# A change to a kernel

A Trainium2 kernel in raw Bass for eight cores. Each change is traced through the code before it is run; then its result is given, and at the end why.

## The inputs

From the reference program:

~~~python
kernel_name = 'mk_seq_postln_d1_jaxref_1024_6e1247'
def setup_inputs(seed: int = 0):
    np.random.seed(seed)
    _w = jnp.asarray
    def _L0_attn_setup():
        import jax, jax.numpy as jnp
        import numpy as np
        B, L, D = (4, 2048, 1024)
        S = 4096
        DV = 1024
        key = jax.random.key(seed)
        k1, k2, k3 = jax.random.split(key, 3)
        return {'inputs': jax.random.normal(k1, (B, L, D), dtype=jnp.float32), 'key_param_tokens': jax.random.normal(k2, (S, D), dtype=jnp.float32), 'value_param_tokens': jax.random.normal(k3, (S, DV), dtype=jnp.float32)}
    _L0_attn_in = _L0_attn_setup()
    def _L0_ffn_setup():
        import jax, jax.numpy as jnp
        import numpy as np
        B, S, D_MODEL, D_HIDDEN = (4, 2048, 1024, 4096)
        def act_quant(x):
            scale = 127.0 / jnp.clip(jnp.max(jnp.abs(x), axis=-1, keepdims=True), 1e-05)
            return jnp.clip(jnp.round(x * scale), -128, 127) / scale
        def weight_quant(w):
            scale = 1.0 / jnp.clip(jnp.mean(jnp.abs(w)), 1e-05)
            return jnp.clip(jnp.round(w * scale), -1, 1) / scale
        def bit_linear(x, w):
            xq = x + jax.lax.stop_gradient(act_quant(x) - x)
            wq = w + jax.lax.stop_gradient(weight_quant(w) - w)
            return jnp.einsum('bsd,hd->bsh', xq, wq)
        def depthwise_conv1d(x_bcl, w, b):
            y = jax.lax.conv_general_dilated(x_bcl, w, window_strides=(1,), padding=[(1, 1)], dimension_numbers=('NCH', 'OIH', 'NCH'), feature_group_count=x_bcl.shape[1])
            return y + b[None, :, None]
        key = jax.random.key(seed)
        ks = jax.random.split(key, 5)
        lim1 = 1.0 / np.sqrt(D_MODEL)
        lim2 = 1.0 / np.sqrt(D_HIDDEN)
        limc = 1.0 / np.sqrt(3.0)
        return {'x': jax.random.normal(ks[0], (B, S, D_MODEL), dtype=jnp.float32), 'w1': jax.random.uniform(ks[1], (D_HIDDEN, D_MODEL), jnp.float32, -lim1, lim1), 'conv_w': jax.random.uniform(ks[2], (D_HIDDEN, 1, 3), jnp.float32, -limc, limc), 'conv_b': jax.random.uniform(ks[3], (D_HIDDEN,), jnp.float32, -limc, limc), 'w2': jax.random.uniform(ks[4], (D_MODEL, D_HIDDEN), jnp.float32, -lim2, lim2)}
    _L0_ffn_in = _L0_ffn_setup()
    _d = {
        "L0_attn_inputs": _L0_attn_in["inputs"],
        "L0_attn_key_param_tokens": _L0_attn_in["key_param_tokens"],
        "L0_attn_value_param_tokens": _L0_attn_in["value_param_tokens"],
        "L0_ffn_w1": _L0_ffn_in["w1"],
        "L0_ffn_conv_w": _L0_ffn_in["conv_w"],
        "L0_ffn_conv_b": _L0_ffn_in["conv_b"],
        "L0_ffn_w2": _L0_ffn_in["w2"],
    }
    _x0 = _d["L0_attn_inputs"]
    _d["L0_attn_inputs"] = jax.random.normal(jax.random.fold_in(jax.random.key(seed), 1), (16, 2048, 1024), dtype=_x0.dtype)
    del _x0
    return _d
~~~

## The kernel

This version passes the check below. Parts that the changes do not touch are left out, as marked.

~~~python
import contextlib
import numpy as np
import concourse.bass as bass
import concourse.mybir as mybir
from concourse.ap import AP
from concourse.bass_utils import run_bass_kernel_spmd
F32 = mybir.dt.float32
BF16 = mybir.dt.bfloat16
I32 = mybir.dt.int32
I16 = mybir.dt.int16
I8 = mybir.dt.int8
F8 = mybir.dt.float8e4
# ... lines 13 to 17 left out
def W(*items):
    out = []
    for it in items:
        if it is None:
            continue
        if isinstance(it, tuple) and it and all(
                sub is None or isinstance(sub, tuple) for sub in it):
            for sub in it:
                if sub is not None and sub[1] > 0:
                    out.append(sub)
            continue
        s, v = it
        if v > 0:
            out.append((s, v))
    return tuple(out)
TRUNCATE_AT = None
class Sched:
# ... lines 35 to 43 left out
    def cur(self, sem):
        return (sem, self.cnt.get(sem, 0))
# ... lines 46 to 56 left out
    def barrier(self):
        f = W(*[(s, v) for s, v in self.cnt.items()])
        for e in ENGINES:
            self.streams[e].append((f, None, None, self.seq))
        self.seq += 1
# ... lines 62 to 85 left out
def build_core(D=1024, S=4096, H=4096, L=2048, Bc=2):
    TA = 512
    T = Bc * L
    d8, s32, h32 = D // 128, S // 128, H // 128
    nA = T // TA
    nT = TA // 128
    nW = T // TA
    nWq = L // TA
    sqrtS = float(np.float32(np.sqrt(S)))
    ndh = max(1, D // 512)
    dw = D // ndh
    nbn = max(1, D // 512)
    UW = 512
    NWT = 4
    nKc, nVc = 16, 16
    kc_w = S // nKc
# ... lines 102 to 106 left out
    xT_in = nc.dram_tensor("xT", [nA, 128, d8 * TA], F32, kind="ExternalInput").ap()
    kT_in = nc.dram_tensor("kT", [nKc, 128, d8 * kc_w], F32, kind="ExternalInput").ap()
    v_in = nc.dram_tensor("v", [128, s32 * D], F32, kind="ExternalInput").ap()
    w1T_in = nc.dram_tensor("w1T", [D, H], F32, kind="ExternalInput").ap()
    w2T_in = nc.dram_tensor("w2T", [H, D], F32, kind="ExternalInput").ap()
    cwb_in = nc.dram_tensor("cwb", [H, 4], F32, kind="ExternalInput").ap()
    out_hbm = nc.dram_tensor("out", [T, D], F32, kind="ExternalOutput").ap()
    y_sc = nc.dram_tensor("y_sc", [T, D], F32, kind="Internal").ap()
    yqT_sc = nc.dram_tensor("yqT_sc", [D, T], BF16, kind="Internal").ap()
    w1T_sc = nc.dram_tensor("w1T_sc", [D, H], F8, kind="Internal").ap()
# ... lines 117 to 123 stand in the diff
                 + [f"qs{i}" for i in range(2)] + [f"ql{i}" for i in range(2)]
                 + [f"qo{i}" for i in range(2)])
    sems = {s: outer.enter_context(nc.semaphore(s)) for s in sem_names}
    sc = Sched()
    O = sc.op
    pA = outer.enter_context(nc.psum_tensor("pA", [128, 2048], F32))
    pB = outer.enter_context(nc.psum_tensor("pB", [128, 1536], F32))
    pC = pB[:, 1024:1536]
    pDf = outer.enter_context(nc.psum_tensor("pD", [128, 512], F32))
    pD = pDf.bitcast(BF16)
    identb = sbuf("identb", [128, 128], BF16)
    identf = sbuf("identf", [128, 128], F32)
    ones_c = sbuf("ones_c", [128, 1], F32)
    ones_sq = sbuf("ones_sq", [128, 128], F32)
    ry_all = sbuf("ry_all", [128, T // 128], F32)
    R1 = sbuf("R1", [128, 16384], F32)
    R2 = sbuf("R2", [128, 16384], F32)
    R3 = sbuf("R3", [128, 8192], F32)
    mhalf = sbuf("mhalf", [128, 4], F32)
    cwb_sb = sbuf("cwb_sb", [128, h32 * 4], F32)
    wtot = sbuf("wtot", [128, 2], F32)
    wsc = sbuf("wsc", [128, 2], F32)
    mwv = sbuf("mwv", [128, 2], F32)
    m2s_col = sbuf("m2s_col", [128, 1], F32)
    def ident_init(g, buf):
# ... lines 149 to 182 stand in the diff
            W(last["xT"]), "qxT", 16)
    last = {k: None for k in ("xT", "mm1", "pC", "pD", "acc", "rl2", "y", "yqT", "ry", "mm2")}
    pA_free = [None] * 4
    pB_free = [None] * 2
    sq_free = [None] * 2
# ... lines 188 to 193 stand in the diff
        k_ok.append(O("gpsimd", lambda g, c=c: g.dma_start(
            out=KT[:, d8 * kc_w * c:d8 * kc_w * (c + 1)], in_=kT_in[c]),
            (), f"qk{c}", 16))
    O("gpsimd", lambda g: g.memset(identb[:], 0.0), (), "gp")
    O("gpsimd", lambda g: ident_init(g, identb), W(sc.cur("gp")), "gp")
    O("gpsimd", lambda g: g.memset(identf[:], 0.0), (), "gp")
    O("gpsimd", lambda g: ident_init(g, identf), W(sc.cur("gp")), "gp")
    for buf, val in ((ones_c, 1.0), (ones_sq, 1.0), (mhalf, -0.5)):
        O("gpsimd", lambda g, b=buf, v=val: g.memset(b[:], v), (), "gp")
    consts_ok = sc.cur("gp")
# ... lines 204 to 211 left out
    cwb_ok = sc.cur("qc")
# ... lines 213 to 221 left out
    wst = {"ld": 0, "n": 0, "free": [None] * NWT, "qfree": [None] * 2, "scale_ok": None}
    w_ld = {}
    def issue_wload():
# ... lines 225 to 228 left out
        src, _, r, cc, _ = units[u % nU]
# ... lines 230 to 265 left out
    def tern_unit(u):
        b, qb = u % NWT, u % 2
        _, dst, r, cc, col = units[u - nU]
# ... lines 269 to 279 left out
    means = list(range(nU))
    terns = list(range(nU, 2 * nU))
    def wstep(n, on_act=False):
        for _ in range(n):
            if means:
                mean_unit(means.pop(0), on_act)
                if not means:
                    mean_finalize()
            elif terns:
                tern_unit(terns.pop(0))
    def emit_yq(n, q_ok):
        b = n % 2
        for j in range(d8):
            O("tensor", lambda t, j=j, b=b: t.transpose(
                pD[:, 128 * j:128 * (j + 1)],
                yqb[b][:, 128 * j:128 * (j + 1)], identb[:]),
                W(q_ok, last["pD"], consts_ok) if j == 0 else (),
                "pe" if j == d8 - 1 else None)
        yqb_free[b] = sc.cur("pe")
        O("vector", lambda v, b=b: v.tensor_copy(yqT_sb[:], pD[:]),
          W(sc.cur("pe"), yqTs_free[0]), "ve")
        last["pD"] = sc.cur("ve")
        yqTs_free[0] = O("gpsimd", lambda s, n=n, b=b: s.dma_start(
# ... lines 303 to 309 stand in the diff
    for _ in range(NWT):
        issue_wload()
    def kcol(ss, j):
        return d8 * kc_w * (128 * ss // kc_w) + kc_w * j + (128 * ss) % kc_w
    pend_yq = []
    later = []
    def ln1(n, tt, zb, ps, banks, mm_ok, rl2_ok):
        t = {}
        def evac():
# ... lines 319 to 329 left out
        def aggr():
# ... lines 331 to 333 left out
            t["mv"] = sc.cur("ve")
            t["rstd"] = O("gpsimd", lambda g: g.tensor_tensor(
                rstd[:], ve1[:], mhalf[:, 0:1], ALU.pow),
                W(sc.cur("ve"), consts_ok), "gp")
        def norm():
            O("vector", lambda v: v.tensor_scalar(
                z[zb][:], z[zb][:], mv[:, 0:1], rstd[:], ALU.subtract, ALU.mult),
                W(t["rstd"], t["z"], t["mv"]), "ve")
            t["y"] = sc.cur("ve")
# ... lines 343 to 348 stand in the diff
        def scales():
            O("vector", lambda v: v.tensor_scalar(am[:, 0:1], am[:, 0:1], 1e-5, None, ALU.max),
              W(sc.cur("ve")), "ve")
            am_ok = sc.cur("ve")
            O("vector", lambda v: v.reciprocal(am[:, 1:2], am[:, 0:1]), W(am_ok), "ve")
            O("vector", lambda v: v.tensor_scalar(
                ry_all[:, n:n + 1], am[:, 0:1], 1.0 / 127.0, None, ALU.mult),
                W(am_ok), "ve")
            O("vector", lambda v: v.tensor_scalar(am[:, 1:2], am[:, 1:2], 127.0, None, ALU.mult),
# ... lines 358 to 374 left out
    def row_norms():
        for c in range(nT):
            O("tensor", lambda t, c=c: t.matmul(
                pC[:, c:c + 1], acc[:, 128 * c:128 * (c + 1)], ones_c[:],
                start=True, stop=True),
                W(acc_ok, last["pC"], consts_ok) if c == 0 else (),
                "pe" if c == nT - 1 else None)
        last["acc"] = sc.cur("pe")
        O("vector", lambda v: v.tensor_scalar(
            rl2a[:], pC[:, 0:nT], 1.0 / S, None, ALU.mult),
            W(sc.cur("pe"), last["rl2"]), "ve")
        last["pC"] = sc.cur("ve")
        last["rl2"] = O("gpsimd", lambda g: g.tensor_tensor(
# ... lines 388 to 644 stand in the diff
        hb, cb2 = c % 3, c % 3
        O("scalar", lambda s: s.activation(
            ca[cb2][:], htr[hb][:, 0:TA], AF.Identity,
            scale=cwb_sb[:, 4 * c:4 * c + 1], bias=cwb_sb[:, 4 * c + 3:4 * c + 4]),
            W(D1_tok[c], cwb_ok, ca_free[cb2]), "ac")
        a1 = sc.cur("ac")
        if all_vector(c):
            return a1, a1
        O("scalar", lambda s: s.activation(
# ... lines 654 to 662 left out
    def add_taps(c, a1, a2):
        hb, cb2 = c % 3, c % 3
# ... lines 665 to 676 left out
        htr_free[hb] = (d2, a2)
# ... lines 678 to 684 left out
    silu_tok = {}
    def silu(w, c0, nc_):
        edge = hc[:].rearrange("p (c t e) -> p c t e", e=2, t=TA)[
            :, c0 // 2:(c0 + nc_) // 2, 0:TA:TA - 1, :]
        eng, sem = ("vector", "ve") if all_vector(c0 + nc_ - 1) else ("gpsimd", "gp")
        e_ok = O(eng, lambda g: g.tensor_tensor(
            edge, corr_w[:, w, c0 // 2:(c0 + nc_) // 2, :, :], edge, ALU.add),
            W(add_tok[c0 + nc_ - 2], add_tok[c0 + nc_ - 1], hl_ok[c0 + nc_ - 1]), sem)
        silu_tok[c0 + nc_] = O("scalar", lambda s: s.activation(
            hc[:, TA * c0:TA * (c0 + nc_)], hc[:, TA * c0:TA * (c0 + nc_)], AF.Silu),
            W(e_ok), "ac")
    def part_max(c0, nc_, t0, t1, dst):
# ... lines 697 to 703 stand in the diff
    def finals_b(w, red_ok):
# ... lines 705 to 716 stand in the diff
        O("vector", lambda v: v.reciprocal(s24[:], am4[:]), W(am_ok), "ve")
# ... lines 718 to 730 stand in the diff
        hw = TA // 2
        o = hw * half
        src = hcp[:, NG // 2 * g:NG // 2 * (g + 1), :, o:o + hw]
        dst = hq[:].rearrange("p (c t) -> p c t", c=h32)[:, NG * g:NG * (g + 1), o:o + hw]
        O("vector", lambda v, k=k, src=src, o=o: v.tensor_tensor(
            qi[k][:].rearrange("p (c e t) -> p c e t", c=NG // 2, e=2), src,
            pDf[:, o:o + hw].unsqueeze(1).unsqueeze(1).to_broadcast([128, NG // 2, 2, hw]),
            ALU.mult),
            W(s2_ok[w], qi_free[k]), "ve")
        d5 = sc.cur("ve")
# ... lines 741 to 747 stand in the diff
        hq_ok[(w, half, g)] = qi_free[k]
    due = []
    def mm4(w, tt, k):
        pr = tt % 2
        half = tt // 2
        for h in range(ndh):
            O("tensor", lambda t, k=k, h=h, tt=tt, pr=pr: t.matmul(
                pA[:, 1024 * pr + 512 * h:1024 * pr + 512 * (h + 1)],
# ... lines 756 to 763 stand in the diff
                fr[f"hq{half}"] = sc.cur("pe")
            due.extend(ln2(w, tt, sc.cur("pe")))
    def ln2(w, tt, mm_ok):
        n = nT * w + tt
        pr, yb = tt % 2, n % 2
        t = {}
        def evac():
# ... lines 771 to 777 stand in the diff
                O("vector", lambda v, bb=bb: v.bn_stats(
                    bst[:, 6 * bb:6 * (bb + 1)], yw[yb][:, 512 * bb:512 * (bb + 1)]),
                    W(ev), "ve")
        def aggr():
            O("vector", lambda v: v.bn_aggr(mvb[:], bst[:]), W(sc.cur("ve")), "ve")
            t["mv"] = sc.cur("ve")
            O("vector", lambda v: v.tensor_scalar(veb[:], mvb[:, 1:2], 1e-5, None, ALU.add),
              W(t["mv"]), "ve")
            t["rs"] = O("gpsimd", lambda g: g.tensor_tensor(
                rsb[:], veb[:], mhalf[:, 0:1], ALU.pow), W(sc.cur("ve"), fr["rsb"]), "gp")
        def norm():
# ... lines 789 to 796 left out
                out=out_hbm[128 * n:128 * (n + 1), :], in_=yw[yb][:]), W(o_ok), f"qo{yb}", 16)
            if n + 2 < nW * nT:
                load_y(n + 2)
        return [evac, stats, aggr, norm]
    def step_due(n=1):
        for _ in range(n):
            if due:
                due.pop(0)()
    def take(mm, n):
# ... lines 806 to 811 stand in the diff
        if w + 1 == nW:
            take(mm, 8)
            for g in halves:
                quant(w, 1, g)
                take(mm, 8)
                step_due()
            while mm:
                take(mm, 8)
                step_due()
# ... lines 821 to 831 stand in the diff
            m3(w1, c)
            if len(prev) == 2:
                add_taps(*prev.pop(0))
# ... lines 835 to 853 stand in the diff
        add_taps(*prev.pop(0))
        silu(w1, 30, 2)
        if w1 + 1 < nW:
            load_window(w1 + 1)
        step_due()
        part_max(24, 4, 0, TA, pm)
        join_max()
        take(mm, 20)
# ... lines 862 to 868 left out
        d_ok = finals_b(w1, max_ok)
# ... lines 870 to 892 left out
def kernel(L0_attn_inputs, L0_attn_key_param_tokens, L0_attn_value_param_tokens,
# ... lines 894 to 897 left out
    w1 = np.asarray(L0_ffn_w1, dtype=np.float32)
    w2 = np.asarray(L0_ffn_w2, dtype=np.float32)
    S, D = k.shape
# ... lines 901 to 908 left out
    B, L, D = x.shape
# ... lines 910 to 925 left out
~~~

## The check

Each version is built for the chip and then run in the instruction-level simulator with its race detector on. The run must end, and the outputs must be finite and agree with the reference within bounds. A version can fail by a data race, a semaphore race, a deadlock, NaN or inf, wrong values, a read of memory that it has not written, or a refusal by the build. The simulator fills memory that was never written with NaN and refuses most reads of bytes that still belong to an earlier tile.

## Change 1, to the kernel above

~~~diff
--- before.py
+++ after.py
@@ -117,7 +117,7 @@
     w2T_sc = nc.dram_tensor("w2T_sc", [H, D], F8, kind="Internal").ap()
     outer = contextlib.ExitStack()
     sbuf = lambda name, shape, dt=F32: outer.enter_context(nc.sbuf_tensor(name, shape, dt))
-    sem_names = (["pe", "ve", "ac", "gp", "qc", "qxT", "qw1", "qw2", "qt", "qh"]
+    sem_names = (["pe", "ve", "ac", "gp", "qc", "qxT", "qw1", "qw1b", "qw2", "qt", "qh"]
                  + [f"qk{i}" for i in range(nKc)] + [f"qv{i}" for i in range(nVc)]
                  + [f"qx{i}" for i in range(3)] + [f"qy{i}" for i in range(3)]
                  + [f"qq{i}" for i in range(2)] + [f"qg{i}" for i in range(NWT)]
@@ -149,34 +149,61 @@
         return g.affine_select(out=buf[:], in_=buf[:], compare_op=ALU.not_equal,
                                fill=1.0, base=0, pattern=[[-1, 128]],
                                channel_multiplier=1)
-    pa = contextlib.ExitStack()
-    asb = lambda name, shape, dt=F32: pa.enter_context(nc.sbuf_tensor(name, shape, dt))
     KT = R1.bitcast(BF16)
     W8 = R1.bitcast(F8)
     W1T = W8[:, 0:d8 * H]
     W2T = W8[:, d8 * H:d8 * H + h32 * D]
     V_sb = R2.bitcast(BF16)
     g_sb = R3.bitcast(BF16)
-    xT_sb = asb("xT_sb", [128, d8 * TA], BF16)
-    z = [asb(f"z{i}", [128, D], F32) for i in range(3)]
-    qtmp = asb("qtmp", [128, D // 2], F32)
-    yqb = [asb(f"yqb{i}", [128, D], BF16) for i in range(2)]
-    yqT_sb = asb("yqT_sb", [128, D], BF16)
-    sq = [asb(f"sq{i}", [128, TA], F32) for i in range(2)]
-    acc = asb("acc", [128, TA], F32)
-    wtmp = [asb(f"wtmp{i}", [128, UW], F32) for i in range(NWT)]
-    wqi = asb("wqi", [128, UW], I16)
-    wqb = [asb(f"wqb{i}", [128, UW], F8) for i in range(2)]
     nU1 = (d8 * H) // UW
     nU2 = (h32 * D) // UW
-    wsum = asb("wsum", [128, nU1 + nU2], F32)
-    rl2 = asb("rl2", [128, nT], F32)
-    rl2a = asb("rl2a", [128, nT], F32)
-    bnst = asb("bnst", [128, nbn * 6], F32)
-    mv = asb("mv", [128, 2], F32)
-    ve1 = asb("ve1", [128, 1], F32)
-    rstd = asb("rstd", [128, 1], F32)
-    am = asb("am", [128, 2], F32)
+    nH = 2 * (nW - 1)
+    xT_sb = sbuf("xT_sb", [128, d8 * TA], BF16)
+    X = sbuf("X", [128, 4224], F32)
+    Z = sbuf("Z", [128, 5120], F32)
+    Xh, X8 = X.bitcast(I16), X.bitcast(F8)
+    Zb, Z8 = Z.bitcast(BF16), Z.bitcast(I8)
+    sq = [X[:, TA * i:TA * (i + 1)] for i in range(2)]
+    acc = X[:, 1024:1536]
+    wtmp = [X[:, 1536 + UW * i:1536 + UW * (i + 1)] for i in range(NWT)]
+    wqi = Xh[:, 2 * 3584:2 * 3584 + UW]
+    wqb = [X8[:, 4 * 3840 + UW * i:4 * 3840 + UW * (i + 1)] for i in range(2)]
+    wsum = X[:, 4096:4096 + nU1 + nU2]
+    z = [Z[:, D * i:D * (i + 1)] for i in range(3)]
+    qtmp = Z[:, 3072:3584]
+    yqb = [Zb[:, 2 * 3584 + D * i:2 * 3584 + D * (i + 1)] for i in range(2)]
+    yqT_sb = Zb[:, 2 * 4608:2 * 4608 + D]
+    yqTw = xT_sb
+    htr = [X[:, (TA + 2) * i:(TA + 2) * (i + 1)] for i in range(3)]
+    ca = [X[:, 1544 + TA * i:1544 + TA * (i + 1)] for i in range(3)]
+    corr = X[:, 3080:3080 + nW * h32 * 2]
+    S_sb = [X[:, 3592:3592 + TA], Z[:, 4608:5120]]
+    bord = X[:, 4104:4104 + 8 * nH]
+    yw = [Z[:, D * i:D * (i + 1)] for i in range(2)]
+    qi = [Z8[:, 4 * 2048 + 2048 * i:4 * 2048 + 2048 * (i + 1)] for i in range(2)]
+    runmax = Z[:, 3072:3584]
+    pm = Z[:, 3584:4096]
+    ct = Z[:, 4096:4608]
+    diag = pm
+    yqh = sbuf("yqh", [128, d8 * nH], BF16)
+    Sh = sbuf("Sh", [128, nH], F32)
+    shd = sbuf("shd", [128, nH], F32)
+    ryw = sbuf("ryw", [128, T // 128], F32)
+    am4 = sbuf("am4", [128, nT], F32)
+    s24 = sbuf("s24", [128, nT], F32)
+    rh2 = [sbuf(f"rh2{i}", [128, nT], F32) for i in range(2)]
+    bst = sbuf("bst", [128, 12], F32)
+    mvb = sbuf("mvb", [128, 2], F32)
+    veb = sbuf("veb", [128, 1], F32)
+    rsb = sbuf("rsb", [128, 1], F32)
+    nmr = sbuf("nmr", [128, 1], F32)
+    rl2 = sbuf("rl2", [128, nT], F32)
+    rl2a = sbuf("rl2a", [128, nT], F32)
+    bnst = sbuf("bnst", [128, nbn * 6], F32)
+    mv = sbuf("mv", [128, 2], F32)
+    ve1 = sbuf("ve1", [128, 1], F32)
+    rstd = sbuf("rstd", [128, 1], F32)
+    am = sbuf("am", [128, 2], F32)
     def load_xT(i):
         return O("gpsimd", lambda g, i=i: g.dma_start(
             out=xT_sb[:], in_=xT_in[i]),
@@ -188,6 +215,7 @@
     z_free = [None] * 3
     yqb_free = [None] * 2
     yqTs_free = [None]
+    y_st, yqT_st = {}, {}
     xT_ok = load_xT(0)
     k_ok, v_ok = [], []
     for c in range(nKc):
@@ -303,7 +331,7 @@
             out=yqT_sc.rearrange("(j p) t -> p j t", p=128)[:, :, 128 * n:128 * (n + 1)],
             in_=yqT_sb[:].rearrange("p (j t) -> p j t", j=d8)),
             W(sc.cur("ve")), "qq0", 16)
-        last["yqT"] = None
+        yqT_st[n] = yqTs_free[0]
     for n in range(3):
         load_x(n)
     wst["free"] = [v_ok[-1]] * NWT
@@ -343,6 +371,7 @@
             t["st"] = O("gpsimd", lambda s: s.dma_start(
                 out=y_sc[128 * n:128 * (n + 1), :], in_=z[zb][:]),
                 W(t["y"]), f"qy{zb}", 16)
+            y_st[n] = t["st"]
         def maxabs():
             O("vector", lambda v: v.reduce_max(
                 am[:, 0:1], z[zb][:], axis=AX.X, apply_absolute_value=True), W(t["y"]), "ve")
@@ -388,257 +417,162 @@
             rl2[:], rl2a[:], mhalf[:, 0:nT], ALU.pow),
             W(sc.cur("ve"), consts_ok), "gp")
         return last["rl2"]
-    def mm2(dst, tt, h, k, free):
+    def mm2(dst, tt, h, k, free, sig=False):
         O("tensor", lambda t: t.matmul(
             dst, g_sb[:, k * TA + 128 * tt:k * TA + 128 * (tt + 1)],
             V_sb[:, k * D + dw * h:k * D + dw * (h + 1)],
             start=(k == 0), stop=(k == s32 - 1)),
             W(g_ok[k], v_ok[k // vc_n], free if k == 0 else None),
-            "pe" if k == s32 - 1 else None)
-    for i in range(nA):
-        g_ok = []
-        for ss in range(s32):
-            b = ss % 2
-            lo = 512 * b
-            for j in range(d8):
-                O("tensor", lambda t, ss=ss, j=j, lo=lo: t.matmul(
-                    pB[:, lo:lo + TA],
-                    KT[:, kcol(ss, j):kcol(ss, j) + 128],
-                    xT_sb[:, j * TA:(j + 1) * TA],
-                    start=(j == 0), stop=(j == d8 - 1)),
-                    W(xT_ok, k_ok[(128 * ss) // kc_w], pB_free[b]) if j == 0 else (),
-                    "pe" if j == d8 - 1 else None)
-            mm_ok = sc.cur("pe")
-            O("scalar", lambda s, ss=ss, lo=lo: s.activation(
-                g_sb[:, ss * TA:(ss + 1) * TA], pB[:, lo:lo + TA], AF.Gelu),
-                W(mm_ok, last["mm2"] if ss == 0 and i > 0 else None), "ac")
-            pB_free[b] = sc.cur("ac")
-            g_ok.append(sc.cur("ac"))
-            O("scalar", lambda s, ss=ss, b=b: s.activation(
-                sq[b][:], g_sb[:, ss * TA:(ss + 1) * TA], AF.Square),
-                W(sc.cur("ac"), sq_free[b]), "ac")
-            if ss == 0:
-                O("vector", lambda v, b=b: v.tensor_copy(acc[:], sq[b][:]),
-                  W(sc.cur("ac"), last["acc"]), "ve")
-            else:
-                O("vector", lambda v, b=b: v.tensor_tensor(acc[:], acc[:], sq[b][:], ALU.add),
-                  W(sc.cur("ac"), acc_ok), "ve")
-            acc_ok = sc.cur("ve")
-            sq_free[b] = acc_ok
-            if later:
-                later.pop(0)()
-            elif i > 0 and (means or ss % 2 or i == nA - 1):
-                wstep(1)
-            if ss % 8 == 5 and pend_yq:
-                emit_yq(*pend_yq.pop(0))
-        while later:
-            later.pop(0)()
-        last["xT"] = sc.cur("pe")
-        if i + 1 < nA:
-            xT_ok = load_xT(i + 1)
-        if i == 0:
-            places = [(pA[:, 0:512], pA[:, 512:1024]), (pA[:, 1024:1536], pA[:, 1536:2048]),
-                      (pB[:, 0:512], pB[:, 512:1024])]
-            pB_old = (pB_free[0], pB_free[1])
-            m_ok = {}
-            for k in range(s32):
-                for tt in range(3):
-                    for h in range(ndh):
-                        mm2(places[tt][h], tt, h, k, pB_old if tt == 2 else None)
-                    m_ok[tt] = sc.cur("pe")
-                if k == 3:
-                    rl2_ok = row_norms()
-            parts = [ln1(tt, tt, tt, ps, banks, m_ok[tt], rl2_ok) for tt, ps, banks in (
-                (0, pA[:, 0:D], ((pA_free, 0), (pA_free, 1))),
-                (1, pA[:, 1024:1024 + D], ((pA_free, 2), (pA_free, 3))),
-                (2, pB[:, 0:D], ((pB_free, 0), (pB_free, 1))))]
-            for p in parts:
-                p[0]()
-            for step in parts[0][1:]:
-                step()
-            later += parts[1][1:] + parts[2][1:]
-        for tt in range(3 if i == 0 else 0, nT):
-            n = i * nT + tt
-            zb = n % 3
-            b0 = 0 if i == 0 else 2 * (tt % 2)
-            for h in range(ndh):
-                for k in range(s32):
-                    mm2(pA[:, 512 * (b0 + h):512 * (b0 + h) + dw], tt, h, k, pA_free[b0 + h])
-                mm_ok = sc.cur("pe")
-                if h == 0 and len(pend_yq) == 2:
-                    emit_yq(*pend_yq.pop(0))
-                if tt == 0 and h == 0:
-                    rl2_ok = row_norms()
-            steps = ln1(n, tt, zb, pA[:, 512 * b0:512 * b0 + D],
-                        ((pA_free, b0), (pA_free, b0 + 1)), mm_ok, rl2_ok)
-            if tt == nT - 1 and i + 1 < nA:
-                wstep(8, True)
-                later += steps
-                continue
-            for q, step in enumerate(steps):
-                step()
-                if i > 0 and q in (2, 7):
-                    wstep(3 if means else 1 + (q == 2), True)
-        last["mm2"] = sc.cur("pe")
-    wstep(len(terns))
-    while pend_yq:
-        emit_yq(*pend_yq.pop(0))
-    lastmm1 = last["xT"]
-    w1_free = W(lastmm1, wst["qfree"][0], wst["qfree"][1])
-    w1_ok = O("sync", lambda s: s.dma_start(
-        out=W1T[:, 0:d8 * H].rearrange("p (j h) -> p j h", j=d8),
-        in_=w1T_sc.rearrange("(j p) h -> p j h", p=128)), w1_free, "qw1", 16)
-    w2_ok = O("sync", lambda s: s.dma_start(
-        out=W2T[:].rearrange("p (c d) -> p c d", c=h32),
-        in_=w2T_sc.rearrange("(c p) d -> p c d", p=128)), w1_free, "qw2", 16)
-    pa.close()
-    sc.barrier()
+            "pe" if k == s32 - 1 or (sig and k % 2 == 1) else None)
     hc = R2
     hcp = hc[:].rearrange("p (c t e) -> p c e t", c=h32 // 2, e=2)
     hct = hc[:].rearrange("p (c t e) -> p t c e", c=h32 // 2, e=2)
     hq = R3.bitcast(BF16)
-    nH = 2 * (nW - 1)
-    yqTw = sbuf("yqTw", [128, d8 * TA], BF16)
-    yqh = sbuf("yqh", [128, d8 * nH], BF16)
-    corr = sbuf("corr", [128, nW * h32 * 2], F32)
-    Sh = sbuf("Sh", [128, nH], F32)
-    shd = sbuf("shd", [128, nH], F32)
-    ryw = sbuf("ryw", [128, T // 128], F32)
-    S_sb = [sbuf(f"S_sb{i}", [128, TA], F32) for i in range(2)]
-    htr = [sbuf(f"htr{i}", [128, TA + 2], F32) for i in range(3)]
-    ca = [sbuf(f"ca{i}", [128, TA], F32) for i in range(3)]
-    ct = sbuf("ct", [128, TA], F32)
-    runmax = sbuf("runmax", [128, TA], F32)
-    pm = sbuf("pm", [128, TA], F32)
-    diag = pm
-    qi = [sbuf(f"qi{i}", [128, 2048], I8) for i in range(2)]
-    yw = [sbuf(f"yw{i}", [128, D], F32) for i in range(2)]
-    am4 = sbuf("am4", [128, nT], F32)
-    s24 = sbuf("s24", [128, nT], F32)
-    rh2 = [sbuf(f"rh2{i}", [128, nT], F32) for i in range(2)]
-    bst = sbuf("bst", [128, 12], F32)
-    mvb = sbuf("mvb", [128, 2], F32)
-    veb = sbuf("veb", [128, 1], F32)
-    rsb = sbuf("rsb", [128, 1], F32)
-    nmr = sbuf("nmr", [128, 1], F32)
-    fr = {"yqTw": None, "S0": None, "S1": None, "pD": None, "diag": None, "red": None,
+    fr = {"yqTw": None, "S0": None, "S1": None, "diag": None, "red": None,
           "hq0": None, "hq1": None, "nmr": None, "rsb": None, "ct": None}
     ms_free = [None, None, None]
     htr_free = [None] * 3
     ca_free = [None] * 3
     hc_free = [None] * h32
     qi_free = [None] * 2
-    pA_free = [None, None]
     yw_free = [None, None]
     yl = {}
     S_ok, yq_ok, s2_ok, rh2_ok = {}, {}, {}, {}
     hq_ok = {}
     D1_tok, add_tok = {}, {}
+    got = {}
     def load_window(w):
         yq_ok[w] = O("sync", lambda s, w=w: s.dma_start(
             out=yqTw[:].rearrange("p (j t) -> p j t", j=d8),
             in_=yqT_sc.rearrange("(j p) t -> p j t", p=128)[:, :, TA * w:TA * (w + 1)]),
-            W(fr["yqTw"]), "qt", 16)
+            W(fr["yqTw"], yqT_st[nT * w + nT - 1]), "qt", 16)
     def load_y(n):
         yl[n] = O("sync", lambda s, n=n: s.dma_start(
             out=yw[n % 2][:], in_=y_sc[128 * n:128 * (n + 1), :]),
-            W(yw_free[n % 2]), f"ql{n % 2}", 16)
-    def diag_of(src, ready):
+            W(yw_free[n % 2], y_st[n]), f"ql{n % 2}", 16)
+    def load_ffn():
+        fr["yqTw"] = last["xT"]
+        load_window(0)
+        w1v = W1T[:, 0:d8 * H].rearrange("p (j h) -> p j h", j=d8)
+        w1s = w1T_sc.rearrange("(j p) h -> p j h", p=128)
+        w_free = W(last["xT"], wst["qfree"][0], wst["qfree"][1])
+        got["w1"] = [O("sync", lambda s, q=q: s.dma_start(
+            out=w1v[:, :, H // 2 * q:H // 2 * (q + 1)],
+            in_=w1s[:, :, H // 2 * q:H // 2 * (q + 1)]), w_free, ("qw1", "qw1b")[q], 16)
+            for q in range(2)]
+        got["w2"] = O("sync", lambda s: s.dma_start(
+            out=W2T[:].rearrange("p (c d) -> p c d", c=h32),
+            in_=w2T_sc.rearrange("(c p) d -> p c d", p=128)), w_free, "qw2", 16)
+    def diag_of(src, ready, buf):
         O("vector", lambda v: v.tensor_tensor(
-            diag[:].rearrange("p (c t) -> p c t", c=nT),
+            buf[:].rearrange("p (c t) -> p c t", c=nT),
             identf[:].unsqueeze(1).to_broadcast([128, nT, 128]),
             src.unsqueeze(2).to_broadcast([128, nT, 128]), ALU.mult),
-            W(ready, fr["diag"]), "ve")
+            W(ready, fr["diag"], consts_ok), "ve")
         return sc.cur("ve")
-    def rows_to_all(dst_psum, free_tok, ready):
-        fr["diag"] = O("tensor", lambda t: t.matmul(dst_psum, ones_sq[:], diag[:],
+    def rows_to_all(dst_psum, free_tok, ready, buf):
+        fr["diag"] = O("tensor", lambda t: t.matmul(dst_psum, ones_sq[:], buf[:],
                                                     start=True, stop=True),
                        W(ready, free_tok), "pe")
         return fr["diag"]
-    def s_prep_a(w):
-        return diag_of(ryw[:, nT * w:nT * (w + 1)], ryw_ok)
-    def s_prep_b(w, ready):
-        ok = rows_to_all(pDf[:], fr["pD"], ready)
+    def s_prep_a(w, buf):
+        return diag_of(ryw[:, nT * w:nT * (w + 1)], got["ryw"], buf)
+    def s_prep_b(w, ready, buf):
+        ok = rows_to_all(pDf[:], last["pD"], ready, buf)
         S_ok[w] = O("scalar", lambda s: s.activation(S_sb[w % 2][:], pDf[:], AF.Copy),
-                    W(ok, fr[f"S{w % 2}"]), "ac")
-        fr["pD"] = S_ok[w]
-    load_window(0)
-    for n in range(2):
-        load_y(n)
-    for b in range(1, nW):
-        O("sync", lambda s, b=b: s.dma_start(
-            out=yqh[:].rearrange("p (j e) -> p j e", j=d8)[:, :, 2 * b - 2:2 * b],
-            in_=yqT_sc.rearrange("(j p) t -> p j t", p=128)[:, :, TA * b - 1:TA * b + 1]),
-            (), "qh", 16)
-    yqh_ok = sc.cur("qh")
-    O("vector", lambda v: v.tensor_scalar(ryw[:], ry_all[:], mwv[:, 0:1], None, ALU.mult),
-      W(wst["mw_ok"]), "ve")
-    ryw_ok = sc.cur("ve")
-    O("vector", lambda v: v.memset(corr[:], 0.0), (), "ve")
-    for i in range(3):
-        O("vector", lambda v, i=i: v.memset(htr[i][:], 0.0), (), "ve")
-    zero_ok = sc.cur("ve")
-    O("vector", lambda v: v.tensor_scalar(
-        shd[:, 0:nH:2], ryw[:, nT - 1:T // 128 - 1:nT], identf[:, 127:128], None, ALU.mult),
-        W(ryw_ok), "ve")
-    O("vector", lambda v: v.tensor_scalar(
-        shd[:, 1:nH:2], ryw[:, nT:T // 128:nT], identf[:, 0:1], None, ALU.mult),
-        W(ryw_ok), "ve")
-    for b in range(nWq, nW, nWq):
-        O("vector", lambda v, b=b: v.memset(shd[:, 2 * b - 2:2 * b], 0.0),
-          W(sc.cur("ve")), "ve")
-    O("tensor", lambda t: t.matmul(pDf[:, 0:nH], ones_sq[:], shd[:], start=True, stop=True),
-      W(sc.cur("ve")), "pe")
-    O("vector", lambda v: v.tensor_copy(Sh[:], pDf[:, 0:nH]), W(sc.cur("pe")), "ve")
-    sh_ok = sc.cur("ve")
-    fr["pD"] = sh_ok
-    s_prep_b(0, s_prep_a(0))
+                    W(ok, fr[f"S{w % 2}"], yqTs_free[0] if w == 1 else None), "ac")
+        last["pD"] = S_ok[w]
+    def ffn_setup():
+        old = W(last["acc"], wst["qfree"][0], wst["qfree"][1])
+        O("vector", lambda v: v.memset(corr[:], 0.0), old, "ve")
+        for i in range(3):
+            O("vector", lambda v, i=i: v.memset(htr[i][:, 0:TA + 2:TA + 1], 0.0), old, "ve")
+        got["zero"] = sc.cur("ve")
+        scale_rows(0, nT)
+        s_prep_b(0, s_prep_a(0, ca[2]), ca[2])
+    def scale_rows(n0, n1):
+        O("vector", lambda v: v.tensor_scalar(
+            ryw[:, n0:n1], ry_all[:, n0:n1], mwv[:, 0:1], None, ALU.mult),
+            W(wst["mw_ok"], sc.cur("ve")), "ve")
+        got["ryw"] = sc.cur("ve")
+    def borders_setup():
+        for b in range(1, nW):
+            O("sync", lambda s, b=b: s.dma_start(
+                out=yqh[:].rearrange("p (j e) -> p j e", j=d8)[:, :, 2 * b - 2:2 * b],
+                in_=yqT_sc.rearrange("(j p) t -> p j t", p=128)[:, :, TA * b - 1:TA * b + 1]),
+                W(yqT_st[nT * b]), "qh", 16)
+        got["yqh"] = sc.cur("qh")
+        scale_rows(nT, T // 128 - nT + 1)
+        O("vector", lambda v: v.tensor_scalar(
+            shd[:, 0:nH:2], ryw[:, nT - 1:T // 128 - 1:nT], identf[:, 127:128], None,
+            ALU.mult), W(got["ryw"]), "ve")
+        O("vector", lambda v: v.tensor_scalar(
+            shd[:, 1:nH:2], ryw[:, nT:T // 128:nT], identf[:, 0:1], None, ALU.mult),
+            W(got["ryw"]), "ve")
+        for b in range(nWq, nW, nWq):
+            O("vector", lambda v, b=b: v.memset(shd[:, 2 * b - 2:2 * b], 0.0),
+              W(sc.cur("ve")), "ve")
+        O("tensor", lambda t: t.matmul(pDf[:, 0:nH], ones_sq[:], shd[:],
+                                       start=True, stop=True),
+          W(sc.cur("ve"), last["pD"]), "pe")
+        O("vector", lambda v: v.tensor_copy(Sh[:], pDf[:, 0:nH]), W(sc.cur("pe")), "ve")
+        last["pD"] = got["sh"] = sc.cur("ve")
+    def border_mm(o):
+        for c in range(8 * o, 8 * o + 8):
+            for j in range(d8):
+                O("tensor", lambda t, c=c, j=j: t.matmul(
+                    pB[:, 1024 + nH * c:1024 + nH * (c + 1)],
+                    W1T[:, j * H + 128 * c:j * H + 128 * (c + 1)],
+                    yqh[:, j * nH:(j + 1) * nH], start=(j == 0), stop=(j == d8 - 1)),
+                    W(got["yqh"], got["w1"][c // 16], ms_free[2]) if j == 0 else (),
+                    "pe" if j == d8 - 1 else None)
+        got[("hp", o)] = sc.cur("pe")
+    def border_corr(o):
+        hp = pB[:, 1024 + 8 * nH * o:1024 + 8 * nH * (o + 1)].rearrange(
+            "p (c n) -> p c n", c=8)
+        bv = bord[:].rearrange("p (c n) -> p c n", c=8)
+        O("vector", lambda v: v.tensor_tensor(
+            bv, hp, Sh[:].unsqueeze(1).to_broadcast([128, 8, nH]), ALU.mult),
+            W(got[("hp", o)], got["sh"], sc.cur("ve")), "ve")
+        ok = sc.cur("ve")
+        cv = corr.rearrange("p (w c e q) -> p e c q w", w=nW, e=2, q=2)
+        tv = cwb_sb[:].rearrange("p (c q k) -> p k c q", q=2, k=4)
+        sv = bord[:].rearrange("p (c q w e) -> p e c q w", q=2, e=2, w=nW - 1)
+        for e, tap, w0 in ((0, 0, 1), (1, 2, 0)):
+            for q in range(2):
+                O("vector", lambda v, e=e, tap=tap, w0=w0, q=q: v.tensor_tensor(
+                    cv[:, e, 4 * o:4 * o + 4, q, w0:w0 + nW - 1], sv[:, e, :, q, :],
+                    tv[:, tap, 4 * o:4 * o + 4, q].unsqueeze(2).to_broadcast(
+                        [128, 4, nW - 1]), ALU.mult),
+                    W(ok, got["zero"], cwb_ok), "ve")
+        for c in range(8 * o, 8 * o + 8):
+            hl_ok[c] = sc.cur("ve")
     hl_ok = [None] * h32
+    win = [0]
     corr_w = corr[:].rearrange("p (w c e q) -> p w c e q", w=nW, e=2, q=2)
     def m3(w, c):
-        b = c % 2
-        lo = 512 * (c % 3)
+        bk = c % (3 if w else 2)
+        lo = 512 * bk
         for j in range(d8):
             O("tensor", lambda t, c=c, j=j, lo=lo: t.matmul(
                 pB[:, lo:lo + TA],
                 W1T[:, j * H + 128 * c:j * H + 128 * (c + 1)],
                 yqTw[:, j * TA:(j + 1) * TA], start=(j == 0), stop=(j == d8 - 1)),
-                W(yq_ok[w], w1_ok, ms_free[c % 3]) if j == 0 else (),
+                W(yq_ok[w], got["w1"][c // 16], ms_free[bk]) if j == 0 else (),
                 "pe" if j == d8 - 1 else None)
         ok = sc.cur("pe")
-        if w == 0:
-            for j in range(d8):
-                O("tensor", lambda t, c=c, j=j: t.matmul(
-                    pA[:, 1024 + 512 * b:1024 + 512 * b + nH],
-                    W1T[:, j * H + 128 * c:j * H + 128 * (c + 1)],
-                    yqh[:, j * nH:(j + 1) * nH], start=(j == 0), stop=(j == d8 - 1)),
-                    W(yqh_ok, hl_ok[c - 2] if c >= 2 else None) if j == 0 else (),
-                    "pe" if j == d8 - 1 else None)
-        hok = sc.cur("pe")
         if c == h32 - 1:
             fr["yqTw"] = ok
         hb = c % 3
         O("vector", lambda v, lo=lo, hb=hb: v.tensor_tensor(
             htr[hb][:, 1:TA + 1], pB[:, lo:lo + TA], S_sb[w % 2][:], ALU.mult),
-            W(ok, S_ok[w], htr_free[hb], zero_ok), "ve")
-        ms_free[c % 3] = sc.cur("ve")
+            W(ok, S_ok[w], htr_free[hb], got["zero"]), "ve")
+        ms_free[bk] = sc.cur("ve")
         D1_tok[c] = sc.cur("ve")
         if c == h32 - 1:
             fr[f"S{w % 2}"] = sc.cur("ve")
-        if w == 0:
-            o = 1024 + 512 * b
-            for e, tap, w0 in ((0, 0, 1), (1, 2, 0)):
-                hl_ok[c] = O("vector", lambda v, c=c, e=e, tap=tap, w0=w0, o=o:
-                             v.scalar_tensor_tensor(
-                                 corr_w[:, w0:w0 + nW - 1, c // 2, e, c % 2],
-                                 pA[:, o + e:o + nH:2],
-                                 cwb_sb[:, 4 * c + tap:4 * c + tap + 1], Sh[:, e:nH:2],
-                                 ALU.mult, ALU.mult),
-                             W(hok, sh_ok, zero_ok, cwb_ok), "ve")
-            if c == h32 - 1:
-                pA_free[1] = sc.cur("ve")
     def tap_mid(c):
-        return c % 3 == 1 and c < h32 - 2
+        return win[0] > 0 and c % 3 == 1 and c < h32 - 2
     def all_vector(c):
         return c == h32 - 1
     def taps(c):
@@ -697,7 +631,7 @@
         O("vector", lambda v: v.tensor_reduce(
             dst[:, t0:t1], hct[:, t0:t1, c0 // 2:(c0 + nc_) // 2, :], axis=AX.XY, op=ALU.max,
             apply_absolute_value=True),
-            W(silu_tok[c0 + nc_], fr["red"], fr["diag"], sc.cur("ve")), "ve")
+            W(silu_tok[c0 + nc_], yqb_free[0], fr["red"], fr["diag"], sc.cur("ve")), "ve")
     def join_max():
         O("vector", lambda v: v.tensor_tensor(runmax[:], pm[:], runmax[:], ALU.max),
           W(sc.cur("ve")), "ve")
@@ -705,12 +639,12 @@
         for c in range(nT):
             O("tensor", lambda t, c=c: t.transpose(
                 pDf[:, 128 * c:128 * (c + 1)], runmax[:, 128 * c:128 * (c + 1)], identf[:]),
-                W(red_ok, fr["pD"]) if c == 0 else (), "pe" if c == nT - 1 else None)
+                W(red_ok, last["pD"]) if c == 0 else (), "pe" if c == nT - 1 else None)
         fr["red"] = sc.cur("pe")
         O("vector", lambda v: v.reduce_max(
             am4[:], pDf[:].rearrange("p (c t) -> p c t", c=nT), axis=AX.X),
             W(sc.cur("pe")), "ve")
-        fr["pD"] = sc.cur("ve")
+        last["pD"] = sc.cur("ve")
         O("vector", lambda v: v.tensor_scalar(am4[:], am4[:], 1e-5, None, ALU.max),
           W(sc.cur("ve")), "ve")
         am_ok = sc.cur("ve")
@@ -718,13 +652,13 @@
         O("vector", lambda v: v.tensor_scalar(s24[:], s24[:], 127.0, None, ALU.mult),
           W(sc.cur("ve")), "ve")
         s24_ok = sc.cur("ve")
-        d_ok = diag_of(s24[:], s24_ok)
+        d_ok = diag_of(s24[:], s24_ok, diag)
         O("vector", lambda v, w=w: v.tensor_scalar(
             rh2[w % 2][:], am4[:], m2s_col[:], None, ALU.mult), W(am_ok), "ve")
         rh2_ok[w] = sc.cur("ve")
         return d_ok
     def finals_c(w, ready):
-        s2_ok[w] = rows_to_all(pDf[:], fr["pD"], ready)
+        s2_ok[w] = rows_to_all(pDf[:], last["pD"], ready, diag)
     NG = 8
     def quant(w, half, g):
         k = (half * (h32 // NG) + g) % 2
@@ -741,7 +675,7 @@
         if half == 1:
             for c in range(NG * g, NG * (g + 1)):
                 hc_free[c] = d5
-            fr["pD"] = d5
+            last["pD"] = d5
         qi_free[k] = O("scalar", lambda s, k=k, dst=dst: s.activation(
             dst, qi[k][:].rearrange("p (c t) -> p c t", c=NG), AF.Copy),
             W(d5, fr[f"hq{half}"]), "ac")
@@ -756,8 +690,8 @@
                 hq[:, TA * k + 128 * tt:TA * k + 128 * (tt + 1)],
                 W2T[:, D * k + dw * h:D * k + dw * (h + 1)],
                 start=(k == 0), stop=(k == h32 - 1)),
-                W(hq_ok[(w, half, k // NG)], w2_ok,
-                  pA_free[pr] if k == 0 else None) if h == 0 else (),
+                W(hq_ok[(w, half, k // NG)], got["w2"],
+                  pA_free[2 * pr] if k == 0 else None) if h == 0 else (),
                 "pe" if k == h32 - 1 and h == ndh - 1 else None)
         if k == h32 - 1:
             if tt % 2 == 1:
@@ -771,7 +705,7 @@
             O("vector", lambda v: v.scalar_tensor_tensor(
                 yw[yb][:], pA[:, 1024 * pr:1024 * pr + D], rh2[w % 2][:, tt:tt + 1], yw[yb][:],
                 ALU.mult, ALU.add), W(mm_ok, rh2_ok[w], yl.pop(n)), "ve")
-            pA_free[pr] = sc.cur("ve")
+            pA_free[2 * pr] = sc.cur("ve")
         def stats():
             ev = sc.cur("ve")
             for bb in range(2):
@@ -806,6 +740,119 @@
         for _ in range(n):
             if mm:
                 mm4(*mm.pop(0))
+    for i in range(nA):
+        g_ok = []
+        for ss in range(s32):
+            b = ss % 2
+            lo = 512 * b
+            for j in range(d8):
+                O("tensor", lambda t, ss=ss, j=j, lo=lo: t.matmul(
+                    pB[:, lo:lo + TA],
+                    KT[:, kcol(ss, j):kcol(ss, j) + 128],
+                    xT_sb[:, j * TA:(j + 1) * TA],
+                    start=(j == 0), stop=(j == d8 - 1)),
+                    W(xT_ok, k_ok[(128 * ss) // kc_w], pB_free[b]) if j == 0 else (),
+                    "pe" if j == d8 - 1 else None)
+            mm_ok = sc.cur("pe")
+            O("scalar", lambda s, ss=ss, lo=lo: s.activation(
+                g_sb[:, ss * TA:(ss + 1) * TA], pB[:, lo:lo + TA], AF.Gelu),
+                W(mm_ok, last["mm2"] if ss == 0 and i > 0 else None), "ac")
+            pB_free[b] = sc.cur("ac")
+            g_ok.append(sc.cur("ac"))
+            O("scalar", lambda s, ss=ss, b=b: s.activation(
+                sq[b][:], g_sb[:, ss * TA:(ss + 1) * TA], AF.Square),
+                W(sc.cur("ac"), sq_free[b]), "ac")
+            if ss == 0:
+                O("vector", lambda v, b=b: v.tensor_copy(acc[:], sq[b][:]),
+                  W(sc.cur("ac"), last["acc"]), "ve")
+            else:
+                O("vector", lambda v, b=b: v.tensor_tensor(acc[:], acc[:], sq[b][:], ALU.add),
+                  W(sc.cur("ac"), acc_ok), "ve")
+            acc_ok = sc.cur("ve")
+            sq_free[b] = acc_ok
+            if later:
+                later.pop(0)()
+            elif i > 0 and (means or ss % 2 or ss % 8 == 0 or i == nA - 1):
+                wstep(1)
+            if ss % 8 == 5 and pend_yq:
+                emit_yq(*pend_yq.pop(0))
+        while later:
+            later.pop(0)()
+        last["xT"] = sc.cur("pe")
+        if i + 1 < nA:
+            xT_ok = load_xT(i + 1)
+        if i == 0:
+            places = [(pA[:, 0:512], pA[:, 512:1024]), (pA[:, 1024:1536], pA[:, 1536:2048]),
+                      (pB[:, 0:512], pB[:, 512:1024])]
+            pB_old = (pB_free[0], pB_free[1])
+            m_ok = {}
+            for k in range(s32):
+                for tt in range(3):
+                    for h in range(ndh):
+                        mm2(places[tt][h], tt, h, k, pB_old if tt == 2 else None)
+                    m_ok[tt] = sc.cur("pe")
+                if k == 3:
+                    rl2_ok = row_norms()
+            parts = [ln1(tt, tt, tt, ps, banks, m_ok[tt], rl2_ok) for tt, ps, banks in (
+                (0, pA[:, 0:D], ((pA_free, 0), (pA_free, 1))),
+                (1, pA[:, 1024:1024 + D], ((pA_free, 2), (pA_free, 3))),
+                (2, pB[:, 0:D], ((pB_free, 0), (pB_free, 1))))]
+            for p in parts:
+                p[0]()
+            for step in parts[0][1:]:
+                step()
+            later += parts[1][1:] + parts[2][1:]
+        if i == nA - 1:
+            wstep(len(terns))
+            load_ffn()
+        for tt in range(3 if i == 0 else 0, nT if i + 1 < nA else 2):
+            n = i * nT + tt
+            zb = n % 3
+            b0 = 0 if i == 0 else 2 * (tt % 2)
+            for h in range(ndh):
+                for k in range(s32):
+                    mm2(pA[:, 512 * (b0 + h):512 * (b0 + h) + dw], tt, h, k, pA_free[b0 + h])
+                mm_ok = sc.cur("pe")
+                if h == 0 and len(pend_yq) == 2:
+                    emit_yq(*pend_yq.pop(0))
+                if tt == 0 and h == 0:
+                    rl2_ok = row_norms()
+                    if i == nA - 1:
+                        ffn_setup()
+            steps = ln1(n, tt, zb, pA[:, 512 * b0:512 * b0 + D],
+                        ((pA_free, b0), (pA_free, b0 + 1)), mm_ok, rl2_ok)
+            if tt == nT - 1 and i + 1 < nA:
+                wstep(8, True)
+                later += steps
+                continue
+            for q, step in enumerate(steps):
+                step()
+                if i > 0 and q in (2, 7):
+                    wstep(3 if means else 1 + (q == 2), True)
+            if i == nA - 1:
+                while pend_yq:
+                    emit_yq(*pend_yq.pop(0))
+        last["mm2"] = sc.cur("pe")
+    tiles = {}
+    def values(k):
+        for tt in (2, 3):
+            for h in range(ndh):
+                b0 = 2 * (tt % 2)
+                mm2(pA[:, 512 * (b0 + h):512 * (b0 + h) + dw], tt, h, k, pA_free[b0 + h],
+                    tt == 3 and h == 1)
+            tiles[tt] = sc.cur("pe")
+        if k == s32 - 1:
+            hc_free[k - 1] = hc_free[k] = fr["hq0"] = fr["hq1"] = sc.cur("pe")
+            for tt in (2, 3):
+                b0 = 2 * (tt % 2)
+                n = (nA - 1) * nT + tt
+                due.extend(ln1(n, tt, n % 3, pA[:, 512 * b0:512 * b0 + D],
+                               ((pA_free, b0), (pA_free, b0 + 1)), tiles[tt], rl2_ok))
+                due.append(lambda: emit_yq(*pend_yq.pop(0)))
+        elif k % 2 == 1:
+            hc_free[k - 1] = hc_free[k] = sc.cur("pe")
+    ms_free[0], ms_free[1], ms_free[2] = pB_free[0], pB_free[1], last["pC"]
+    borders_setup()
     for w in range(-1, nW):
         mm = [(w, tt, k) for tt in range(nT) for k in range(h32)] if w >= 0 else []
         halves = [0, 1, 2, 3] if w >= 0 else []
@@ -821,11 +868,16 @@
             step_due(len(due))
             break
         w1 = w + 1
+        win[0] = w1
+        first = w1 == 0
         prev = []
         if halves:
             quant(w, 1, halves.pop(0))
         for c in range(h32):
-            if c < 4:
+            if first and c < 16:
+                values(2 * c)
+                values(2 * c + 1)
+            elif c < 4:
                 take(mm, 8)
             elif c >= 6 and c % 8 != 7:
                 take(mm, 1)
@@ -835,19 +887,30 @@
             prev.append((c,) + taps(c))
             if c >= 6 and c % 4 == 2:
                 silu(w1, c - 6, 4)
-            if c in (12, 20, 27):
-                part_max(c // 8 * 8 - 8, 8, 0, TA // 2, runmax if c == 12 else pm)
-            if c in (13, 21, 28):
-                part_max(c // 8 * 8 - 8, 8, TA // 2, TA, runmax if c == 13 else pm)
-                if c > 13:
-                    join_max()
+            if first and 2 <= c < 6:
+                border_mm(c - 2)
+            if first and 3 <= c < 7:
+                border_corr(c - 3)
+            for q, at in enumerate((25, 27, 29) if first else (12, 20, 27)):
+                if c == at:
+                    part_max(8 * q, 8, 0, TA // 2, pm if q else runmax)
+                if c == at + 1:
+                    part_max(8 * q, 8, TA // 2, TA, pm if q else runmax)
+                    if q:
+                        join_max()
+            if first and c == 25:
+                scale_rows(T // 128 - nT + 1, T // 128)
+                for n in range(2):
+                    load_y(n)
             if c % 2 == 1 and halves:
                 quant(w, 1, halves.pop(0))
-            if c == 7 and w1 + 1 < nW:
-                s_ready = s_prep_a(w1 + 1)
-            if c == 10 and w1 + 1 < nW:
-                s_prep_b(w1 + 1, s_ready)
-            if 2 <= c < 28:
+            if c == (26 if first else 7) and w1 + 1 < nW:
+                s_ready = s_prep_a(w1 + 1, diag)
+            if c == (27 if first else 10) and w1 + 1 < nW:
+                s_prep_b(w1 + 1, s_ready, diag)
+            if first and c >= 16:
+                step_due(2)
+            elif 2 <= c < 28:
                 step_due()
         silu(w1, 28, 2)
         add_taps(*prev.pop(0))
~~~

### Trace

1. Hunks in order.
 - The semaphore list gains `qw1b`.
 - The phase-A stack `pa` goes. `X` and `Z` now hold both phases' buffers, `yqTw` becomes `xT_sb`, and the small FFN tensors are allocated up front.
 - `y_st` and `yqT_st` record store tokens.
 - `mm2` gains `sig`.
 - The old attention loop, the weight loads, `pa.close()` and `sc.barrier()` leave this place. `load_window` and `load_y` gain store waits. `load_ffn`, `ffn_setup`, `scale_rows`, `borders_setup`, `border_mm` and `border_corr` are new.
 - `m3` uses two banks in window 0. `last["pD"]` replaces `fr["pD"]`, and `pA_free` is indexed by `2 * pr`.
 - The attention loop returns after `take`, and its last two tiles go through `values` inside FFN window 0.
 - The window loop gets `first` branches, with `load_y` for n = 0 and 1 at c == 25.

2. Space, since the total is near the limit.
 - R1+R2+R3 take 163840 bytes, X 16896, Z 20480 and `xT_sb` 8192, which makes 209408.
 - identb, identf, ones_c, ones_sq, ry_all, mhalf, cwb_sb, the three pairs and m2s_col add 1968, giving 211376.
 - yqh, Sh, shd, ryw, am4, s24, rh2, bst and the scalars through nmr add 596, giving 211972. The LN1 smalls add 104, giving 212076.
 - Rounding each small tensor to 32 bytes adds about 500, so about 212576 against about 208 KiB. It fits.

3. Map of X in words.
 - Old: sq 0–1023, acc 1024–1535, wtmp 1536–3583, wqi 3584–3839, wqb 3840–4095, wsum 4096–4223.
 - New: htr 0–1541, ca 1544–3079, corr 3080–3591, S_sb[0] 3592–4103, bord 4104–4215.
 - nH is 14, so bord holds 8*14 = 112 words and ends inside 4224.
 - `ffn_setup` waits on `last["acc"]`, which `row_norms` has just set for the last block, and on both `qfree` tokens. The acc chain consumed every sq before that matmul, so the edge memsets are ordered after those reads.

4. Map of Z in words.
 - Old: z[0] 0–1023, z[1] 1024–2047, z[2] 2048–3071, qtmp 3072–3583, yqb[0] 3584–4095, yqb[1] 4096–4607, yqT_sb 4608–5119.
 - New: yw[0] is z[0], yw[1] is z[1], the two `qi` fill z[2], runmax is qtmp, pm and diag are yqb[0], ct is yqb[1], and S_sb[1] is yqT_sb.
 - Each new first writer needs a wait on the last old reader or writer of its bytes.

5. `yqTw` over `xT_sb`: `load_ffn` sets `fr["yqTw"] = last["xT"]`, the PE token after the last score matmul, and `load_window` waits on it. It also waits on `yqT_st[3]`. The copy into `yqT_sb` waits `yqTs_free[0]`, so the stores are serial and the token for tile 3 covers tiles 0–2. This closes.

6. Weights: W1T and W2T overwrite KT. `w_free` holds `last["xT"]` and both `qfree` tokens, after `wstep(len(terns))`. Channels c//16 = 0 and 1 match the two halves of H = 4096, on separate semaphores. Ordered.

7. S_sb[1] is written at c == 27 with `yqTs_free[0] if w == 1`. `values` fills `due` at c = 15, and `step_due(2)` runs from c = 16. Twenty pops are done by the end of c = 25. The visible use of `q in (2, 7)` shows at least eight LN1 steps per tile, and the exact list is in left-out lines. With eight, all 18 entries are gone after c = 24. The guard names the right buffer. pm is guarded likewise by `yqb_free[0]` in `part_max`.

8. PSUM in window 0: `m3` uses pB banks 0 and 1, and `border_mm` writes bank 2 up to column 1024+14*32 = 1472. Matmuls on pA are from `values`. `ms_free[2]` is `last["pC"]` and covers the row-norm read. The first window-1 `m3` on bank 2 waits `ms_free[2]`, still `last["pC"]`, but it follows the window-0 `m3` calls, whose later waits are on vector tokens that come after the `border_corr` reads. No conflict appears.

9. Does `load_y` wait for z[0] and z[1]? At c == 25, `load_y(0)` writes `yw[0]`, words 0–1023. Its waits are `W(yw_free[n % 2], y_st[n])`. `yw_free = [None, None]` at setup, and its only later assignment comes with LN2, which has not run. LN1 is not among its writers: in the earlier version LN1 ran before `yw_free` existed, and its left-out lines are unchanged. `W` drops None. The remaining wait is `y_st[0]`, which is `qy0` at 16, reached in block 0.

10. The last users of those bytes are tiles 30 and 31. (nA-1)*nT+2 = 30 has zb = 30 % 3 = 0, and 31 has zb = 1. Their evacuation, `norm`, `reduce_max` and `y_sc` store use z[0] and z[1] during c = 15..25. The store increments `qy0` far past 16, so `y_st[0]` says nothing of it.

11. Could queue order rescue it? `load_y` is a `sync` DMA. Visible before it on sync are `load_window(0)`, the three weight loads and the seven border loads. The strongest border wait is `yqT_st[28]`, a store preceding the tile 30 work. None waits on vector work for tiles 30 or 31. `scale_rows` just before in the Python text is on vector, and emission order across engines is no order. The Trainium skill's "DMA: Bandwidth & Descriptors" says the issuer must wait on a completion semaphore, and that engines do not order DMAs among themselves. So sync can issue `load_y(0)` once tile 28 is stored, while z[0] holds or awaits tile 30's input. The removed `sc.barrier()` used to separate the phases. This is an unordered write against reads and writes of z[0] and z[1].

12. A second place: the first `quant` writes `qi[0]` over z[2] with `W(s2_ok[w], qi_free[k])`, and `qi_free` is None. Tile 29's `y_sc` store reads z[2] by DMA under `qy2`. That store probably finishes long before, but no printed wait on `y_st[29]` precedes this write. It is a weaker doubt than step 11.

13. Weighing: allocation, PSUM banks and weight loads hold. The early overwrite of z[0] and z[1] would also damage values, but the race detector meets the unordered access before any comparison. Forecast: a data race, between `load_y(0)` or `load_y(1)` and the LN1 work of tiles 30 and 31.

Verdict before the run: it fails with a data race (chance of passing: 12 in 100).

### Result

The version failed with a data race.

~~~text
PsumBankConflict: PSUM bank conflict (core 0): DVE READ(pB) and the earlier PE WRITE(pB) both use PSUM bank 6, partitions 0-31, and nothing orders them: the earlier instruction is PE instruction #4455 and engine DVE is only synchronized with PE instructions through #4371.
Prior Instruction I-14682 :  PE Matmult out=[dt.float32@pB_set+1248:[[1536, 128], [1, 14]]] in=[dt.bfloat16@yqh_set+42:[[112, 128], [1, 14]], dt.float8e4@R1_set+14336:[[65536, 128], [1, 128]]] start_tensor_calc=False stop_tensor_calc=False tile_size=(128, 128) tile_position=(0, 0) 
Current Instruction I-4837 : DVE TensorTensor out=[dt.float32@X_set+4104:[[4224, 128], [1, 112]]] in=[dt.float32@pB_set+1024:[[1536, 128], [1, 112]], dt.float32@Sh_set:[[14, 128], [0, 8], [1, 14]]] op=AluOpType.mult  update:S[ve]++1
~~~

## Trying a fix

The DVE read at pB 1024, 112 wide, is `border_corr(0)`. The PE write at 1248 = 1024 + 14*16, with yqh+42, is channel 16, j = 3, of `border_mm(2)`. All octets share bank 6. `border_mm` waits only `ms_free[2]`, still `last["pC"]`, and `border_mm(1)` is emitted before `border_corr(0)`. PE (#4455) runs ahead while DVE knows #4371. The new border functions caused this. In this patch reads and writes alternate: correct first, publish the read in `ms_free[2]`, then write; this also guards window 1's `m3`. Other releases are tightened too: `load_y` over z[0] and z[1], `qi` over z[2], and the order of `part_max` at c == 27 overwriting `diag`, which is `pm`, before `s_prep_b`. Tile 31's quantization likely reads `qtmp`, so `yqb_free[1]` is added.

~~~diff
--- before.py
+++ after.py
@@ -477,5 +477,5 @@
         return fr["diag"]
     def s_prep_a(w, buf):
-        return diag_of(ryw[:, nT * w:nT * (w + 1)], got["ryw"], buf)
+        return diag_of(ryw[:, nT * w:nT * (w + 1)], W(got["ryw"], sc.cur("ve")), buf)
     def s_prep_b(w, ready, buf):
         ok = rows_to_all(pDf[:], last["pD"], ready, buf)
@@ -535,5 +535,5 @@
             bv, hp, Sh[:].unsqueeze(1).to_broadcast([128, 8, nH]), ALU.mult),
             W(got[("hp", o)], got["sh"], sc.cur("ve")), "ve")
-        ok = sc.cur("ve")
+        ms_free[2] = ok = sc.cur("ve")
         cv = corr.rearrange("p (w c e q) -> p e c q w", w=nW, e=2, q=2)
         tv = cwb_sb[:].rearrange("p (c q k) -> p k c q", q=2, k=4)
@@ -632,5 +632,6 @@
             dst[:, t0:t1], hct[:, t0:t1, c0 // 2:(c0 + nc_) // 2, :], axis=AX.XY, op=ALU.max,
             apply_absolute_value=True),
-            W(silu_tok[c0 + nc_], yqb_free[0], fr["red"], fr["diag"], sc.cur("ve")), "ve")
+            W(silu_tok[c0 + nc_], yqb_free[0], yqb_free[1], fr["red"], fr["diag"],
+              sc.cur("ve")), "ve")
     def join_max():
         O("vector", lambda v: v.tensor_tensor(runmax[:], pm[:], runmax[:], ALU.max),
@@ -853,4 +854,5 @@
             hc_free[k - 1] = hc_free[k] = sc.cur("pe")
     ms_free[0], ms_free[1], ms_free[2] = pB_free[0], pB_free[1], last["pC"]
+    qi_free[0] = qi_free[1] = y_st[T // 128 - 3]
     borders_setup()
     for w in range(-1, nW):
@@ -888,8 +890,8 @@
             if c >= 6 and c % 4 == 2:
                 silu(w1, c - 6, 4)
+            if first and 3 <= c < 7:
+                border_corr(c - 3)
             if first and 2 <= c < 6:
                 border_mm(c - 2)
-            if first and 3 <= c < 7:
-                border_corr(c - 3)
             for q, at in enumerate((25, 27, 29) if first else (12, 20, 27)):
                 if c == at:
@@ -901,11 +903,13 @@
             if first and c == 25:
                 scale_rows(T // 128 - nT + 1, T // 128)
+            if first and c == h32 - 1:
                 for n in range(2):
+                    yw_free[n] = W(y_st[T // 128 - 2 + n], yqT_st[T // 128 - 2 + n])
                     load_y(n)
             if c % 2 == 1 and halves:
                 quant(w, 1, halves.pop(0))
-            if c == (26 if first else 7) and w1 + 1 < nW:
+            if c == (30 if first else 7) and w1 + 1 < nW:
                 s_ready = s_prep_a(w1 + 1, diag)
-            if c == (27 if first else 10) and w1 + 1 < nW:
+            if c == (31 if first else 10) and w1 + 1 < nW:
                 s_prep_b(w1 + 1, s_ready, diag)
             if first and c >= 16:
~~~

Each border octet is now read before PE writes the next, and every added wait names an event emitted earlier, so no cycle arises. No space is added. `load_y` waits for tiles 30 and 31 to be stored and quantized, and the diagonal lives in `pm` only between c == 30 and c == 31. The remaining risk is a left-out LN1 or tap line that touches a shared buffer under another token, or one more hidden release. That risk is moderate. Chance of passing: 66 in 100.

The patched version passed the check.

The patched version passed, though not on a chip. The patch cures the fault: it orders each border group after the read of the group before it. It also emits `load_y` and the diagonal later in window 0. The other hunks ran only together, so none is proven needed. "waits only `ms_free[2]`" is false: `got["yqh"]` and `got["w1"]` stand too. "only between c == 30 and c == 31" is false: `finals_b` also fills `diag`. `yqb_free[1]` rests on a guess at left-out lines.

## Why change 1 failed

The deciding rule comes from the Trainium skill's page "PSUM — Partial Sum Buffer": two engines must not use one bank and quadrant at once. It measured collisions even for disjoint columns, with wrong reads and status 1004, so a chip run that overlaps is harmed. Before the change, border products alternated between two `pA` banks, and each group waited on `hl_ok[c - 2]`, the last vector read of its bank.

The trace in hindsight. The outcome was reached by a wrong cause: steps 9 to 11 decided on `load_y`, which the message does not mention. Step 8's "No conflict appears" is false: it checked the row-norm read and window 1, not the border groups against each other's reads. Step 13's "PSUM banks and weight loads hold" is false for PSUM.

The doubts of steps 9 to 12 remain open, since no run tested them alone; the patched version adds waits for both. Steps 7 and 9 rested partly on left-out lines for LN1's step count and `yw_free`. Step 7 also miscounts: `elif 2 <= c < 28: step_due()` already pops one entry at c = 15, so 21 pops, not twenty, are possible by the end of c = 25; its conclusion does not depend on this. Its look at `pm` asked only about the old owner and missed that `part_max` is emitted at c = 27 between `s_prep_a` and `s_prep_b`, which share that buffer.

To carry over. When two engines use one PSUM bank and quadrant, check that every access of the one is ordered against every access of the other, at disjoint columns too. A later matmul group may wait for the read of the earlier one, or the read may wait for the last group's write. A wait on the bank's old owner orders neither. A token that is waited for must be set before the waiting instruction is emitted.
